# A change to a kernel

A Trainium2 kernel in raw Bass. Each change is traced through the code before it is run; then its result is given, and at the end why.

## The inputs

The reference program's inputs, by name, type and shape:

~~~text
x: float32 [6250, 256]
src: int32 [100000]
dst: int32 [100000]
edge_weight: float32 [100000]
L0_gnn_W_weight: float32 [256, 256]
L0_gnn_W_bias: float32 [256]
L0_ffn_W_ih: float32 [1024, 256]
L0_ffn_W_hh: float32 [1024, 256]
L0_ffn_b_ih: float32 [1024]
L0_ffn_b_hh: float32 [1024]
L0_ffn_W_lin: float32 [2, 256]
L0_ffn_b_lin: float32 [2]
L0_ffn_fw_att: float32 [1, 256]
L0_ffn_bw_att: float32 [1, 256]
~~~

## The kernel

This version passes the check below. Parts that the changes do not touch are left out, as marked.

~~~python
from contextlib import ExitStack
import concourse.bass as bass
from concourse import mybir
N, D, E = 6250, 256, 100000
P = 128
G4 = 4 * D
H = D // 2
EP = 125
EC = E // EP
EMPTY = 64 * P
SEGS, SEGL = 125, 50
NB = SEGL
# ... lines 13 to 21 left out
TIL = tuple(-(-(EP * CC * n + NB * (P - 1)) // P) for n in PORTIONS)
# ... lines 23 to 27 left out
RING = 16
HALF = 8
AHEAD = 4
HOTS = 8
PSR = 4
# ... lines 33 to 38 stand in the diff
OU = 10
EPS = 1e-5
CLOSED = -1.0e4
def build(nc, A, out, slow_sweeps=SEGS - 1, tol=TOL):
    f32, i32, u8 = mybir.dt.float32, mybir.dt.int32, mybir.dt.uint8
# ... lines 44 to 48 left out
    ds = bass.ds
    RMAX = bass.bass_isa.ReduceOp.max
    sup_d = nc.dram_tensor("support_scratch", [N, D], f32).ap()
    rec_d = [nc.dram_tensor(f"record_scratch{p}", [RROWS[p], 2 * BLK], f32).ap() for p in range(2)]
    xp_d = nc.dram_tensor("gate_input_scratch", [SEGL, P, XC], f32).ap()
    with ExitStack() as ctx:
# ... lines 55 to 58 left out
        def sem(name):
            return ctx.enter_context(nc.semaphore(name))
        big_a = sb("big_a", [P, NB, D])
        big_b = sb("big_b", [P, NB, D])
        big_c = sb("big_c", [P, NB, D])
        consts = sb("consts_sb", [P, 5, P])
        ident, iota, before, shift, ones = (consts[:, i, :] for i in range(5))
# ... lines 66 to 74 left out
        w_gnn = sb("w_gnn", [P, 2, D])
        b_gnn = sb("b_gnn", [P, D])
# ... lines 77 to 83 left out
        fw = sb("fw", [P, D])
        bw = sb("bw", [P, D])
# ... lines 86 to 102 left out
        stats = sb("stats", [P, NB, 6])
# ... lines 104 to 127 left out
        src_sb = at(flat_pr, 0, EP, EC, dt=i32)
        dst_sb = at(flat_pr, EC, EP, EC, dt=i32)
        bk = at(flat_pr, 2 * EC, EP, EC, dt=bf16)
        w_sb = at(late, 0, EP, EC)
# ... lines 132 to 150 left out
        masks = [at(flat_a, 0, EP, 25, BB, CC, dt=bf16), at(flat_c, 7296, EP, 10, BB, CC, dt=bf16),
                 at(flat_c, 0, EP, 5, BB, CC, dt=bf16)]
        def mask(k, n):
            home, first = (0, 0) if k < 25 else (1, 25) if k < 35 else (2, 35)
            return masks[home][:, k - first:k - first + n, :, :]
        ring = at(flat_a, 0, P, RING, D)
        slot_h = at(flat_a, 4096, EP, 2, P, CC, dt=bf16)
        col_h = at(flat_a, 6656, EP, 2, NPOS, CC, dt=bf16)
        col_v = at(flat_a, 7296, EP, 2, 6, NPOS, CC, dt=bf16)
        rect = at(flat_a, 11136, P, -(-TMAX // P), 2 * P)
        spread = at(flat_a, 0, CHUNKS, CHUNKS, 2, BB)
        pos_i, slot_i, line_i, grp_i = (at(flat_a, 7296 + i * EC, EP, EC, dt=i32) for i in range(4))
        from_b, row_b = (at(flat_a, 11136 + i * SIDE * GRP * BB, P, SIDE, GRP, BB) for i in range(2))
        pack_i, low_i = (at(flat_a, 7296 + i * TMAX, P, TMAX, dt=i32) for i in range(2))
        act_if = at(flat_c, 4096, P, 2, 2, SEGS)
        prods = at(flat_c, 4600, P, 2, 2, SEGS)
        act_g = at(flat_c, 5100, P, 2, SEGS)
        c_s = at(flat_c, 5350, P, 2, 2, SEGS)
        act_o = at(flat_c, 5850, P, 2, SEGS)
        act_c = at(flat_c, 6100, P, 2, SEGS)
        h_s = at(flat_c, 6350, P, 2, 2, SEGS)
# ... lines 172 to 174 left out
        run, diff, base, t_s, t_o, w_even, w_odd = (late[0:SEGS, i * D:(i + 1) * D] for i in range(7))
        weighed = (w_even, w_odd)
        own = big_a[0:SEGS, :, :]
        x1 = big_b[0:SEGS, :, :]
        gate_in = [pr[:, q, 0:XC].rearrange("p (c k) -> p c k", c=8) for q in range(2)]
        bank = [pb(f"bank{i}", [P, 512]) for i in range(8)]
# ... lines 181 to 183 left out
        load_s = sem("load_sources")
        load_e = sem("load_edges")
        load_x = sem("load_x")
# ... lines 187 to 209 left out
        gi_r = sem("block_rows_staged")
        rec_l = sem("records_loaded")
        turned = sem("records_transposed")
        unpacked = sem("records_unpacked")
        go = sem("gpsimd_may_issue")
# ... lines 215 to 220 stand in the diff
        oh_r = sem("onehot_ready")
        prod = sem("tile_product_done")
        added = sem("tile_added")
        var_r = sem("variance_ready")
        sq = sem("sqrt_done")
# ... lines 226 to 244 left out
        a_o = [sem(f"act_o_done{x}") for x in range(2)]
        a_c = [sem(f"tanh_c_done{x}") for x in range(2)]
        p_r = [sem(f"state_products_ready{x}") for x in range(2)]
        c_r = [sem(f"c_ready{x}") for x in range(2)]
        h_r = [sem(f"h_ready{x}") for x in range(2)]
# ... lines 250 to 260 left out
        o_v = sem("outputs_done")
        segt = sem("segment_totals_ready")
        segp = sem("segment_prefix_done")
        res = sem("result_ready")
# ... lines 265 to 284 stand in the diff
            sp.dma_start(fw[:], A["fw"].partition_broadcast(P)).then_inc(load_w, 16)
            sp.dma_start(bw[:], A["bw"].partition_broadcast(P)).then_inc(load_w, 16)
            for i, name in enumerate(("b_ih", "b_hh", "w_lin")):
                sp.dma_start(rows_8[8 * i:min(8 * i + 8, 20), :], A[name].rearrange("(c p) -> c p", p=P)
                             ).then_inc(load_w, 16)
            def store_support(t, q):
                sp.wait_ge(pr_r, t + 1)
                sp.dma_start(sup_d.rearrange("(k l) f -> k l f", l=SEGL)[:, t, :], pr[0:SEGS, q, 0:D]
# ... lines 293 to 305 left out
            for name, tile in (("w_ih", w_ih), ("w_hh", w_hh)):
                sp.dma_start(tile[:, :, :], A[name].rearrange("(k p) f -> p k f", p=P)).then_inc(load_w, 16)
            load_records(1)
            def store_gate_input(j, l, q):
                sp.wait_ge(xe_r[1], j + 1)
                row = l if isinstance(l, int) else sp.snap(l)
                sp.dma_start(xp_d[ds(row, 1), :, :].rearrange("o p n -> p (o n)"), pr[:, q, 0:XC]).then_inc(st2[q], 16)
            with sp.Fori(0, LEAD // 2) as it:
                for q in range(2):
                    store_gate_input(it * 2 + q, it * 2 + (SEGL - LEAD + q), q)
            with sp.Fori(LEAD // 2, SEGL // 2) as it:
                for q in range(2):
                    store_gate_input(it * 2 + q, it * 2 + (q - LEAD), q)
            def load_gate_input(u, l, q):
# ... lines 320 to 322 left out
                sp.dma_start(pr[:, q, 0:XC], xp_d[ds(row, 1), :, :].rearrange("o p n -> p (o n)")).then_inc(xp_l[q], 16)
            for q in range(2):
                sp.wait_ge(st2[q], 16 * (SEGL // 2))
            with sp.Fori(SEGL // 2, WARM // 2) as it:
                for q in range(2):
                    load_gate_input(it * 2 + q, it * 2 + (q - LEAD), q)
# ... lines 329 to 334 stand in the diff
                with sp.Fori(0, slow_sweeps) as sweep:
# ... lines 336 to 346 stand in the diff
            G.memset(nothing[:, 0:max(RROWS) // P * 2 * BLK], 0.0).then_inc(zeroed, 1)
            pool.wait_ge(rec_zero, 32)
            def add_blocks(p, k, q, rows, earlier_chunks):
                pool.wait_ge(evac, k + 3)
                if not isinstance(earlier_chunks, int) or earlier_chunks > 0:
                    pool.wait_ge(scat[1 - q], earlier_chunks)
                pool.sem_inc(go, 1)
                for g in range(GRP):
                    pool.indirect_dma_start(
                        out=rec_d[p], out_offset=bass.IndirectOffsetOnAxis(ap=rows(g), axis=0),
                        in_=stg_r[:, q, g, :], in_offset=None, compute_op=ALU.add).then_inc(scat[q], 16)
# ... lines 358 to 360 left out
            def gather_half(first, at_tile, q, count):
                pool.wait_ge(gst, at_tile + 1)
                pool.sem_inc(go, 1)
                for j in range(count):
                    s = (first + q * HALF + j) % RING
# ... lines 366 to 377 left out
            with pool.Fori(1, TIL[0] // RING) as it:
# ... lines 379 to 386 left out
            with pool.Fori(0, TIL[1] // RING) as it:
# ... lines 388 to 392 left out
            def output(j, n, q):
                w = weighed[q]
                pool.wait_ge(terms_r, n + 1)
                if not isinstance(n, int) or n > 0:
                    pool.wait_ge(o_v, n)
                G.tensor_tensor(t_s, run, diff, ALU.mult)
                G.tensor_tensor(t_o, w, bw[0:SEGS, :], ALU.mult).then_inc(step_t, 1)
                pool.wait_ge(step_t, n + 1)
                G.tensor_tensor(run, run, w, ALU.add)
                G.tensor_tensor(t_s, t_s, t_o, ALU.subtract).then_inc(step_s, 1)
                pool.wait_ge(step_s, n + 1)
                mine = own[:, ds(j, 1), :].rearrange("k l f -> k (l f)")
                G.tensor_tensor(mine, mine, t_s, ALU.add).then_inc(o_v, 1)
# ... lines 406 to 408 left out
            with pool.Fori(1, SEGL // 2) as it:
# ... lines 410 to 421 left out
        def _(act):
            act.wait_ge(load_c, 32)
            nc.scalar.copy(slot_iota[:], iota.rearrange("p (s o) -> p s o", o=1).broadcast_to([P, P, CC]))
            nc.scalar.copy(chunk_eye[:], ident[0:CHUNKS, 0:CHUNKS]).then_inc(iota_r, 1)
            def sqrt_var(n, nth):
                act.wait_ge(var_r, nth)
                nc.scalar.activation(tmp[0:SEGS, 0:n], var[0:SEGS, 0:n], ACT.Sqrt).then_inc(sq, 1)
            def copy_transposed(t, q, ready, used, out_ready, first=False, at_bank=0):
                act.wait_ge(ready, t + 1)
                if not first:
# ... lines 432 to 434 left out
            sqrt_var(NB, 1)
            for t in range(NB):
                copy_transposed(t, t % 2, xt_p, pj, xt_r, t < 2, 4 + t % 2)
            def stage_gather(tile0, q, count=HALF):
                nc.scalar.copy(stg_g[:, q, 0:count], row_of[:, ds(tile0, count)]).then_inc(gst, 1)
            def stage_rows(k, q, done):
                act.wait_ge(scat[q], done)
                nc.scalar.copy(stg_i[:, q, :], where_b[:, ds(k, 1), :].rearrange("p o g -> p (o g)")).then_inc(gi_r, 1)
# ... lines 443 to 446 left out
            with act.Fori(1, TIL[0] // RING) as it:
# ... lines 448 to 460 left out
            with act.Fori(1, TIL[1] // RING) as it:
# ... lines 462 to 468 left out
            def copy_input(j, q, first=False):
                copy_transposed(j, q, xt_p2, pj2[1], xt_r2, first, 6)
            def seed(u, q, w):
                if not isinstance(u, int) or u >= 2:
                    for x in range(2):
                        act.wait_ge(a_o[x], u - 1)
# ... lines 475 to 477 left out
            def seed_made(u, q, w):
                act.wait_ge(xe_r[0], u + 1)
                act.wait_ge(xe_r[1], u + 1)
                seed(u, q, w)
            def seed_loaded(u, pair, q, w):
                act.wait_ge(xp_l[q], pair * 16 - (SEGL // 2 * 16 - 16))
                seed(u, q, w)
            sqrt_var(LEAD, 2)
# ... lines 486 to 515 stand in the diff
            with act.Fori((LEAD - 2) // 2, MADE // 2 - 1) as it:
                for q in range(2):
                    step(it * 2 + q, q, it * 2 + (q + 3))
                    seed_made(it * 2 + (q + 2), q, 1)
            step(MADE - 2, 0, SEGL - 1)
            seed_made(MADE, 0, 1)
            step(MADE - 1, 1)
            seed_made(MADE + 1, 1, 1)
            with act.Fori(MADE // 2, (WARM - 2) // 2) as it:
# ... lines 525 to 536 stand in the diff
                with act.Fori(0, slow_sweeps) as sweep:
                    u0, m0 = sweep * SEGL + STEPS, sweep * (SEGL // 2) + STEPS // 2
                    for q in range(2):
                        seed_loaded(u0 + q, m0, q, 2)
                    act.sem_inc(ago, 1)
# ... lines 542 to 551 stand in the diff
            def link(ins):
                count[0] += 1
                ins.then_inc(v, 1)
                dve.wait_ge(v, count[0])
# ... lines 556 to 562 stand in the diff
            dve.wait_ge(load_c, 32)
            V.tensor_scalar(band[:], iota[:, 0:2 * CHUNKS], float(CHUNKS - 1), None, ALU.is_equal)
            V.memset(run_c[:, 0:1], 0.0)
            dve.wait_ge(iota_r, 1)
            wide = [EP, SIDE, BB, CC]
            for k in range(0, CHUNKS, SIDE):
                V.tensor_tensor(
                    mask(k, SIDE),
                    bk[:, k * CC:(k + SIDE) * CC].rearrange("p (k o c) -> p k o c", o=1, c=CC).broadcast_to(wide),
                    slot_iota[0:EP, 0:BB, :].rearrange("p (o b) c -> p o b c", o=1).broadcast_to(wide),
                    ALU.is_equal).then_inc(masked, 1)
            V.scalar_tensor_tensor(rank_b[:], ident, float(RANKED), before, ALU.mult, ALU.add)
            link(V.tensor_reduce(sums[:, 0:1], before, AX.X, ALU.add))
            V.tensor_scalar(block_no[:, 1:2], sums[:, 0:1], -1.0, float(2 * P - 1), ALU.mult, ALU.add)
            link(V.tensor_scalar(block_no[:, 0:1], sums[:, 0:1], -1.0, float(P - 1), ALU.mult, ALU.add))
            split = float(PORTIONS[0])
# ... lines 579 to 585 stand in the diff
            link(V.tensor_scalar(val[:, 2, :], part_i, float(P), None, ALU.mult))
            link(V.tensor_scalar(part_i, dst_sb, 7, None, ALU.arith_shift_right))
            V.tensor_scalar(val[:, 4, :], part_i, float(P * P), None, ALU.mult)
            link(V.tensor_copy(val[:, 1, :], w_sb))
            link(V.tensor_tensor(part_f, w_sb, val[:, 1, :], ALU.subtract))
# ... lines 591 to 594 left out
            link(V.tensor_tensor_scan(cum[:, 0:hb], bank[4][0:CHUNKS, 0:hb], w_sb[0:CHUNKS, 0:hb], 0.0,
                                      ALU.add, ALU.bypass))
            link(V.tensor_tensor_scan(cum[:, hb:], bank[5][0:CHUNKS, 0:hb], w_sb[0:CHUNKS, 0:hb],
                                      cum[:, hb - 1:hb], ALU.add, ALU.bypass))
# ... lines 599 to 607 left out
            link(V.tensor_scalar(wi, bank[6][0:CHUNKS, P:P + BB], float(P - 1), None, ALU.add))
            link(V.tensor_scalar(wi, wi, 7, None, ALU.arith_shift_right))
            link(V.tensor_copy(tiles_f, wi))
            link(V.tensor_tensor_scan(ends, tiles_f, tiles_f, 0.0, ALU.add, ALU.bypass))
            V.tensor_copy(pause[:], ones[:, 0:1]).then_inc(ends_r, 1)
            link(V.tensor_tensor(runs_f, ends, tiles_f, ALU.subtract))
            link(V.scalar_tensor_tensor(wi, runs_f, float(P), bank[6][0:CHUNKS, 0:BB], ALU.mult, ALU.add))
# ... lines 615 to 618 left out
            link(V.scalar_tensor_tensor(wi, runs_f, float(BLK - 1), cnt, ALU.add, ALU.add))
            link(V.tensor_scalar(wi, wi, 4, None, ALU.arith_shift_right))
            link(V.tensor_copy(cnt, wi))
            link(V.tensor_tensor_scan(first_b, cnt, cnt, 0.0, ALU.add, ALU.bypass))
            link(V.tensor_tensor(first_b, first_b, cnt, ALU.subtract))
            link(V.tensor_tensor(row_d, row_d, first_b, ALU.subtract))
            link(V.scalar_tensor_tensor(runs_f, first_b, float(BLK), runs_f, ALU.mult, ALU.add))
            link(V.tensor_tensor(runs_f, runs_f, run_c[:, 0:BB], ALU.subtract))
            per = [CHUNKS, BB, CC]
            link(V.tensor_tensor(base_i.rearrange("k (b c) -> k b c", c=CC), cum.rearrange("k (b c) -> k b c", c=CC),
                                 runs_f.rearrange("k (b o) -> k b o", o=1).broadcast_to(per), ALU.add))
# ... lines 630 to 639 left out
            def take_ranks(k):
                x = 2 * (k % 2)
                dve.wait_ge(rank_p, k + 1)
                for y in range(2):
                    ins = V.tensor_reduce(
                        posf2[y][:, k * CC:(k + 1) * CC],
                        bank[x + y][0:EP, 0:hb].rearrange("p (b c) -> p c b", c=CC), AX.X, ALU.max)
# ... lines 647 to 663 left out
            for k in range(0, CHUNKS, SIDE):
                V.tensor_tensor(
                    spread[:, k:k + SIDE, :, :].rearrange("p k x b -> p k (x b)"),
                    several(block_c[:].rearrange("p x b -> p (x b)"), SIDE),
                    ident[0:CHUNKS, k:k + SIDE].rearrange("p (k o) -> p k o", o=1).broadcast_to(
                        [CHUNKS, SIDE, 2 * BB]), ALU.mult).then_inc(spread_r, 1)
            LINKS = 9
            def moments(at, slot):
                V.bn_stats(stats[0:SEGS, slot, :], x1[:, at, :])
            def variances(n, at, then):
                then(V.memset(pause[:], 0.0))
                def rows(a):
                    return a[0:SEGS, 0:n]
                even, odd = stats[0:SEGS, 0:n, 1], stats[0:SEGS, 0:n, 4]
                V.tensor_tensor(rows(var), stats[0:SEGS, 0:n, 2], stats[0:SEGS, 0:n, 5], ALU.add)
                V.tensor_tensor(rows(tmp), even, odd, ALU.add)
                then(V.tensor_tensor(rows(sums), even, odd, ALU.subtract))
                V.tensor_scalar(mean[0:SEGS, at:at + n], rows(tmp), 0.5, None, ALU.mult)
                then(V.tensor_tensor(rows(sums), rows(sums), rows(sums), ALU.mult))
                then(V.scalar_tensor_tensor(rows(var), rows(sums), D / 4.0, rows(var), ALU.mult, ALU.add))
                V.tensor_scalar(rows(var), rows(var), 1.0 / D, EPS, ALU.mult, ALU.add).then_inc(var_r, 1)
            def scales(n, at, nth, then):
                def rows(a):
                    return a[0:SEGS, 0:n]
                dve.wait_ge(sq, nth)
                dve.sem_inc(dgo, 1)
                then(V.reciprocal(rows(sums), rows(tmp)))
                then(V.tensor_tensor(rows(tmp), rows(sums), rows(sums), ALU.mult))
                then(V.tensor_tensor(rows(tmp), rows(tmp), rows(var), ALU.mult))
                then(V.tensor_scalar(rows(tmp), rows(tmp), -0.5, 1.5, ALU.mult, ALU.add))
                then(V.tensor_tensor(rstd[0:SEGS, at:at + n], rows(sums), rows(tmp), ALU.mult))
            def normalise(t, q, row, ready, free, first=False):
                if not first:
                    dve.wait_ge(free, t - 1)
                V.tensor_scalar(xn[0:SEGS, q:q + 1, :], x1[:, ds(row, 1), :], mean[0:SEGS, ds(row, 1)],
                                rstd[0:SEGS, ds(row, 1)], ALU.subtract, ALU.mult).then_inc(ready, 1)
            def evacuate_support(t, q, first=False):
                dve.wait_ge(pj, t + 1)
                if not first:
                    dve.wait_ge(st0[q], 16 * (t // 2))
                V.tensor_tensor(pr[0:SEGS, q, 0:D], bank[6 + q][0:SEGS, 0:D], b_gnn[0:SEGS, :], ALU.add
                                ).then_inc(pr_r, 1)
            def rows_of_blocks(i):
# ... lines 707 to 711 left out
                numbers = block_no[:].rearrange("p (o g w) -> p o g w", o=1, w=1).broadcast_to(shape)
                link(V.tensor_tensor(from_b, numbers, got[:, :, 0:1, :].broadcast_to(shape), ALU.is_ge))
                ins = V.tensor_tensor(row_b, from_b, got[:, :, 1:2, :].broadcast_to(shape), ALU.mult)
# ... lines 715 to 717 left out
                V.tensor_tensor(where_b[:, i * SIDE:(i + 1) * SIDE, :], from_b[:, :, :, 0],
                                several(block_no[:], SIDE), ALU.add).then_inc(where_r, 1)
            def build(k, q):
                dve.wait_ge(permed, k + 1)
                s = slot_b[:, ds(k * CC, CC)]
                c = col_b[:, ds(k * CC, CC)]
                V.tensor_tensor(col_h[:, q, :, :], several(c, NPOS), slot_iota[0:EP, 0:NPOS, :], ALU.is_equal
                                ).then_inc(col_r, 1)
                V.tensor_tensor(slot_h[:, q, :, :], several(s, P), slot_iota[0:EP, :, :], ALU.is_equal)
                dve.wait_ge(col_r, k + 1)
                shape = [EP, 6, NPOS, CC]
                V.tensor_tensor(
                    col_v[:, q, :, :, :],
                    col_h[:, q, :, :].rearrange("p (o n) c -> p o n c", o=1).broadcast_to(shape),
                    val[:, :, ds(k * CC, CC)].rearrange("p k (o c) -> p k o c", o=1).broadcast_to(shape),
                    ALU.mult).then_inc(built, 1)
            def copy_records(k, q, done):
# ... lines 735 to 738 left out
                for g in range(GRP):
                    ins = V.tensor_reduce(stg_r[:, q, g, :].rearrange("p (r v) -> p v r", v=2), got[:, g],
                                          AX.X, ALU.add)
                ins.then_inc(evac, 1)
            def unpack(p):
# ... lines 744 to 747 left out
                    ins = V.tensor_copy(pack_i[:, i:i + n], bank[i // 512][:, 0:n])
                    V.tensor_copy(w_of[:, a + i:a + i + n], bank[2 + i // 512][:, 0:n])
                link(ins)
                V.tensor_scalar(low_i[:, 0:T], pack_i[:, 0:T], P - 1, None, ALU.bitwise_and)
                link(V.tensor_scalar(pack_i[:, 0:T], pack_i[:, 0:T], 7, None, ALU.arith_shift_right))
# ... lines 753 to 759 stand in the diff
            dve.sem_inc(permed, 2)
            dve.sem_inc(evac, 2)
            dve.sem_inc(added, PSR)
            build(0, 0)
# ... lines 764 to 766 left out
            scales(NB, 0, 1, link)
# ... lines 768 to 788 left out
            def onehot(t, s):
                dve.wait_ge(prod, t + (RING - HOTS + 1))
                V.tensor_scalar(oneh[:, s % HOTS, 0:SEGS], iota[:, 0:SEGS], src_of[:, ds(t, 1)], w_of[:, ds(t, 1)],
                                ALU.is_equal, ALU.mult).then_inc(oh_r, 1)
            def add_tile(t, s, at):
                dve.wait_ge(prod, t + (RING + 1))
                dve.wait_ge(added, t + PSR)
                V.tensor_tensor(at, at, bank[4 + s % PSR][0:SEGS, 0:D], ALU.add).then_inc(added, 1)
            def blocks(t, n):
                dve.reg_load(regs[0:n], table[0:1, ds(t, n)])
                return [dve.snap(r, min_val=0, max_val=(NB - 1) * D) for r in regs[0:n]]
            def tiles(p, t, offset, n):
                vals = blocks(t, n)
                for j in range(n):
# ... lines 803 to 805 left out
                    add_tile(t + j, s, acc[0:SEGS, ds(vals[j], D)])
            K0 = PORTIONS[0]
            def portion(p):
# ... lines 809 to 812 left out
                with dve.Fori(0, whole) as it:
# ... lines 814 to 827 left out
            def row_of_input(j):
                return j + (SEGL - LEAD) if j < LEAD else j - LEAD
            def normalise_input(j, q, row, first=False):
                normalise(j, q, row, xn_r2, xt_p2, first)
            def take_input(j, q, first=False):
                for x in range(2):
                    dve.wait_ge(pj2[x], j + 1)
                    if not first:
                        dve.wait_ge(seeded[x], j - 1)
                        dve.wait_ge(st2[q], j * 8 - q * 8)
                    b = bias[:, 4 * x:4 * x + 4].rearrange("p (c o) -> p c o", o=1).broadcast_to([P, 4, SEGS])
                    V.tensor_tensor(gate_in[q][:, 4 * x:4 * x + 4, 2:XW],
                                    bank[4 + x][:, 0:4 * SEGS].rearrange("p (c k) -> p c k", c=4), b, ALU.add
                                    ).then_inc(xe_r[x], 1)
            for i in range(LEAD):
                moments(SEGL - LEAD + i, i)
            variances(LEAD, SEGL - LEAD, link)
            dve.wait_ge(load_w, 16 * 8)
            V.memset(h_s[:, 0, 0, :], 0.0).then_inc(h_r[0], 1)
            V.memset(h_s[:, 0, 1, :], 0.0).then_inc(h_r[1], 1)
            V.memset(c_s[:, 0, :, :], 0.0)
            dve.wait_ge(small_t, 1)
# ... lines 850 to 885 stand in the diff
                    dve.wait_ge(o_v, n - 1)
                h = bank[7][0:SEGS, 0:2 * (P + 1)].rearrange("k (x f) -> k x f", x=2)[:, :, 0:P]
                V.tensor_scalar(gate[:, q:q + 1], bank[7][0:SEGS, P:P + 1], b_gap[:, 0:1], None, ALU.is_gt
                                ).then_inc(gate_r, 1)
                V.scalar_tensor_tensor(own[:, ds(j, 1), :].rearrange("k l (x f) -> k (l x) f", x=2), h, 2.0,
                                       x1[:, ds(j, 1), :].rearrange("k l (x f) -> k (l x) f", x=2), ALU.mult, ALU.add)
# ... lines 892 to 902 stand in the diff
                    take_input(it * 2 + (q + 2), q)
                    normalise_input(it * 2 + (q + 4), q, it * 2 + (q + 4 - LEAD))
            for q in range(2):
                chain(SEGL - 4 + q, q)
                take_input(SEGL - 2 + q, q)
            V.tensor_tensor(diff, fw[0:SEGS, :], bw[0:SEGS, :], ALU.subtract)
            V.memset(run, 0.0).then_inc(begun, 1)
# ... lines 910 to 913 left out
            V.tensor_tensor(back[1][:, 0:1], cols_8[:, 19:20], cols_8[:, 17:18], ALU.subtract).then_inc(anew, 1)
            with dve.Fori(SEGL // 2 - 1, WARM // 2) as it:
                for q in range(2):
                    chain(it * 2 + q, q)
# ... lines 918 to 930 stand in the diff
            link(V.tensor_tensor(gap[:, 1, :, :], c_s[:, 0, :, 0:SEGS - 1], start[:, 1, :, 1:SEGS], ALU.subtract))
# ... lines 932 to 942 stand in the diff
                    dve.wait_ge(h_r[1], u0 + (sweep + 1))
                    V.tensor_copy(gap[:, 0, :, :], h_s[:, 0, :, 0:SEGS - 1])
                    V.tensor_copy(gap[:, 1, :, :], c_s[:, 0, :, 0:SEGS - 1]).then_inc(kept, 1)
                    dve.wait_ge(kept, sweep + 1)
                    V.memset(run, 0.0)
                    V.memset(h_s[:, 0, :, 0:1], 0.0)
                    V.memset(c_s[:, 0, :, 0:1], 0.0)
                    V.tensor_copy(c_s[:, 0, :, 1:SEGS], gap[:, 1, :, :])
# ... lines 951 to 979 stand in the diff
            hb = BB * CC // 2
            for k in range(CHUNKS):
                if k % SIDE == 0:
                    pe.wait_ge(masked, k // SIDE + 1)
                m = mask(k, 1).rearrange("p k b c -> p (k b c)")
                for y in range(2):
                    ins = mm(bank[4 + y][0:CHUNKS, 0:hb], band[0:EP, CHUNKS - 1 - k:2 * CHUNKS - 1 - k],
# ... lines 987 to 990 left out
            mm(bank[6][0:CHUNKS, 0:BB], earlier, cnt, start=True, stop=True)
            mm(bank[6][0:CHUNKS, P:P + BB], same, cnt, start=True, stop=True).then_inc(runs, 1)
            pe.wait_ge(ends_r, 1)
            mm(bank[7][0:NB, 0:2], ends[:, 0:NB], leader, start=True, stop=True).then_inc(ends_t, 1)
            pe.wait_ge(base_r, 1)
            def ranks(k):
# ... lines 997 to 1000 left out
                pick = chunk_eye[:, k:k + 1].broadcast_to([CHUNKS, EP])
                for y in range(2):
                    part = slice(y * hb, (y + 1) * hb)
                    mm(bank[x + y][0:EP, 0:hb], rank_b[0:EP, 0:EP], m[:, part], start=True, stop=False)
                    mm(bank[x + y][0:EP, 0:hb], pick, low_b[:, part], start=False, stop=False)
                    ins = mm(bank[x + y][0:EP, 0:hb], pick, high_b[:, part], start=False, stop=True)
                ins.then_inc(rank_p, 1)
            for k in range(CHUNKS):
                ranks(k)
                if k == 0:
                    pe.wait_ge(ge_done, 1)
                    one = band[0:NB, CHUNKS - 1:CHUNKS]
                    mm(bank[4][0:1, 0:512], one, tile_ge[:, 0:512], start=True, stop=True)
                    mm(bank[5][0:1, 0:TILES - 512], one, tile_ge[:, 512:TILES], start=True, stop=True
                       ).then_inc(table_s, 1)
            for i in range(CHUNKS // SIDE):
# ... lines 1017 to 1019 left out
                mm(bank[6 + i % 2][:, 0:SIDE * 2 * BB], ones[0:CHUNKS, :],
                   spread[:, i * SIDE:(i + 1) * SIDE, :, :].rearrange("p k x b -> p (k x b)"), start=True, stop=True
                   ).then_inc(wide_p, 1)
            def transpose_rows(t, q, ready, copied, done, first=False, at_bank=0):
                pe.wait_ge(ready, t + 1)
                if not first:
                    pe.wait_ge(copied, t - 1)
# ... lines 1027 to 1030 left out
            def project_support(t, q, first=False):
                pe.wait_ge(xt_r, t + 1)
                if not first:
                    pe.wait_ge(pr_r, t - 1)
                for k in range(2):
                    ins = mm(bank[6 + q][0:SEGS, 0:D], xt[:, q, k, 0:SEGS], w_gnn[:, k, :], start=k == 0, stop=k == 1)
                ins.then_inc(pj, 1)
            def permute(k, q):
                pe.wait_ge(built, k + 1)
                pe.wait_ge(evac, k + 1)
                for c in range(CC):
                    ins = mm(bank[q][:, 0:6 * NPOS], slot_h[:, q, :, c],
# ... lines 1043 to 1056 left out
            pe.sem_inc(prod, RING)
# ... lines 1058 to 1066 left out
            def tile(t, s, nth):
                pe.wait_ge(oh_r, t + 1)
                pe.wait_ge(gat[s % RING], nth * 16)
# ... lines 1070 to 1102 left out
            def project_input(j, q, first=False):
                pe.wait_ge(xt_r2, j + 1)
                for x in range(2):
                    if not first:
                        pe.wait_ge(xe_r[x], j)
                    for c in range(4):
                        g = (4 * x + c) * P
                        for k in range(2):
                            ins = mm(bank[4 + x][:, c * SEGS:(c + 1) * SEGS], w_ih[:, k, g:g + P],
                                     xt[:, q, k, 0:SEGS], start=k == 0, stop=k == 1)
                    ins.then_inc(pj2[x], 1)
            def recur(u, q, extra=0):
                def product(k, x, c):
                    g = (4 * x + c) * P
                    return mm(bank[2 * q + x][:, c * SEGS:(c + 1) * SEGS], w_hh[:, k, g:g + P], h_s[:, q, k, :],
# ... lines 1118 to 1120 left out
                pe.wait_ge(h_r[0], u + (extra + 1))
# ... lines 1122 to 1125 left out
                pe.wait_ge(h_r[1], u + (extra + 1))
# ... lines 1127 to 1134 left out
            def turn_back(n, q):
                if not isinstance(n, int) or n > 0:
                    pe.wait_ge(terms_r, n)
                mm(bank[7][0:SEGS, 0:P + 1], h_s[:, q, 0, :], back[0], start=True, stop=True)
                mm(bank[7][0:SEGS, P:2 * P + 1], h_s[:, q, 1, :], back[1], start=False, stop=True,
# ... lines 1140 to 1145 left out
            with pe.Fori(0, SEGL // 2 - 2) as it:
# ... lines 1147 to 1155 left out
            with pe.Fori(SEGL // 2 - 1, WARM // 2) as it:
# ... lines 1157 to 1159 left out
            recur(WARM, 0)
            recur(WARM + 1, 1)
            turn_back(0, 1)
            with pe.Fori(1, SEGL // 2) as it:
                recur(it * 2 + WARM, 0)
                turn_back(it * 2 - 1, 0)
                recur(it * 2 + (WARM + 1), 1)
                turn_back(it * 2, 1)
# ... lines 1168 to 1173 stand in the diff
                with pe.Fori(0, slow_sweeps) as sweep:
                    u0, n0 = sweep * SEGL + STEPS, sweep * SEGL + SEGL
                    recur(u0, 0, sweep + 1)
                    recur(u0 + 1, 1, sweep + 1)
                    turn_back(n0, 1)
                    pe.sem_inc(pgo, 1)
                    with pe.Fori(1, SEGL // 2) as it:
                        u, n = sweep * SEGL + it * 2 + STEPS, sweep * SEGL + it * 2 + SEGL
                        recur(u, 0, sweep + 1)
                        turn_back(n - 1, 0)
                        recur(u + 1, 1, sweep + 1)
                        turn_back(n, 1)
# ... lines 1186 to 1194 stand in the diff
    from concourse.bass_utils import run_bass_kernel_spmd as run
    def gates_first(a):
        parts = a.reshape(4, 2, H, *a.shape[1:])
        return parts[[2, 0, 1, 3]].swapaxes(0, 1).reshape(a.shape)
    def edges(name, empty):
        laid = np.full(EP * EC, empty, a[name].dtype)
# ... lines 1201 to 1206 left out
    consts[2] = np.triu(np.ones((P, P)), 1)
    consts[3] = np.eye(P, k=1)
    consts[4] = 1.0
    arrays = {
        "x": a["x"], "src": edges("src", EMPTY), "dst": edges("dst", 0), "edge_weight": edges("edge_weight", 0),
# ... lines 1212 to 1214 left out
        "w_lin": a["L0_ffn_W_lin"].reshape(2 * D), "b_lin": a["L0_ffn_b_lin"],
        "fw": a["L0_ffn_fw_att"].reshape(D), "bw": a["L0_ffn_bw_att"].reshape(D),
# ... lines 1217 to 1222 left out
    out = nc.dram_tensor("out", (N, D), mybir.dt.float32, kind="ExternalOutput").ap()
    build(nc, aps, out)
    r = run(nc, [arrays], core_ids=[0])
    return r.results[0]["out"]
~~~

## The check

Each version is built for the chip and then run in the instruction-level simulator with its race detector on. The run must end, and the outputs must be finite and agree with the reference within bounds. A version can fail by a data race, a semaphore race, a deadlock, NaN or inf, wrong values, a read of memory that it has not written, or a refusal by the build. The simulator fills memory that was never written with NaN and refuses most reads of bytes that still belong to an earlier tile.

## Change 1, to the kernel above

~~~diff
--- before.py
+++ after.py
@@ -33,6 +33,7 @@
 WARM = 64
 FIFTIETH, FRACTION = 5243, 18
 LEAD = WARM - SEGL
+STATS = 8
 XW = SEGS + 2
 XC = 8 * XW
 TOL = 2.0 ** -19
@@ -215,6 +216,7 @@
         dgo = sem("vector_may_loop")
         pgo = sem("tensor_may_loop")
         ago = sem("scalar_may_loop")
+        sgo = sem("sync_may_end")
         gst = sem("gather_rows_staged")
         gat = [sem(f"gathered{i}") for i in range(RING)]
         ends_r = sem("bucket_ends_ready")
@@ -265,20 +267,31 @@
         out_s = sem("result_stored")
         block = ctx.enter_context(nc.Block())
         STEPS = WARM + SEGL
+        STORES = SEGL // OU * 32
+        def homes(x, far):
+            if far:
+                return (bank[4][:, x * 2 * SEGS:(x + 1) * 2 * SEGS].rearrange("p (c k) -> p c k", c=2),
+                        bank[5 + x][:, 0:SEGS])
+            return act_if[:, x, :, :], act_o[:, x, :]
         def scattered(n, q):
             return 2 * 16 * ((n + 1 - q) // 2)
+        PARTS = ((0, 112), (112, SEGS))
         @block.sync
         def _(sp):
-            sp.dma_start(src_sb, A["src"].rearrange("(p c) -> p c", p=EP)).then_inc(load_s, 16)
+            def load_edges_of(tile, name, loaded):
+                for a, b in PARTS:
+                    sp.dma_start(tile[a:b, :], A[name].rearrange("(p c) -> p c", p=EP)[a:b, :]).then_inc(loaded, 16)
+            load_edges_of(src_sb, "src", load_s)
             sp.dma_start(consts[:], A["consts"].rearrange("k p f -> p k f")).then_inc(load_c, 16)
-            sp.dma_start(w_sb, A["edge_weight"].rearrange("(p c) -> p c", p=EP)).then_inc(load_e, 16)
-            sp.dma_start(dst_sb, A["dst"].rearrange("(p c) -> p c", p=EP)).then_inc(load_e, 16)
+            load_edges_of(w_sb, "edge_weight", load_e)
+            load_edges_of(dst_sb, "dst", load_e)
             sp.dma_start(tile_iota, A["tile_iota"][0:TMAX].partition_broadcast(NB)).then_inc(load_c, 16)
             sp.wait_ge(zeroed, 1)
             for p in range(2):
                 sp.dma_start(rec_d[p].rearrange("(p a) k -> p (a k)", p=P),
                              nothing[:, 0:RROWS[p] // P * 2 * BLK]).then_inc(rec_zero, 16)
-            sp.dma_start(x1, A["x"].rearrange("(k l) f -> k l f", l=SEGL)).then_inc(load_x, 16)
+            for a, b in PARTS:
+                sp.dma_start(x1[a:b, :, :], A["x"].rearrange("(k l) f -> k l f", l=SEGL)[a:b, :, :]).then_inc(load_x, 16)
             sp.dma_start(w_gnn[:, :, :], A["w_gnn"].rearrange("(k p) f -> p k f", p=P)).then_inc(load_g, 16)
             sp.dma_start(b_gnn[:], A["b_gnn"].partition_broadcast(P)).then_inc(load_g, 16)
             sp.dma_start(b_lin[:], A["b_lin"].partition_broadcast(SEGS)).then_inc(load_w, 16)
@@ -329,6 +342,13 @@
             with sp.Fori(WARM // 2, STEPS // 2) as it:
                 for q in range(2):
                     load_gate_input(it * 2 + q, it * 2 + (q - WARM), q)
+            def store_result(nth):
+                for i in range(SEGL // OU):
+                    sp.wait_ge(res, nth * (SEGL // OU) + i + 1)
+                    for a, b in PARTS:
+                        sp.dma_start(out.rearrange("(k l) f -> k l f", l=SEGL)[a:b, i * OU:(i + 1) * OU, :],
+                                     own[a:b, i * OU:(i + 1) * OU, :]).then_inc(out_s, 16)
+            store_result(0)
             sp.wait_ge(flg, 1)
             ok = sp.value_load(flag[0:1, 0:1], min_val=0, max_val=1)
             with sp.If(ok == 0):
@@ -336,11 +356,10 @@
                     with sp.Fori(0, SEGL // 2) as it:
                         for q in range(2):
                             load_gate_input(sweep * SEGL + it * 2 + (STEPS + q), it * 2 + q, q)
-            for i in range(SEGL // OU):
-                sp.wait_ge(res, i + 1)
-                sp.dma_start(out.rearrange("(k l) f -> k l f", l=SEGL)[:, i * OU:(i + 1) * OU, :],
-                             own[:, i * OU:(i + 1) * OU, :]).then_inc(out_s, 16)
-            sp.wait_ge(out_s, 16 * (SEGL // OU))
+                store_result(1)
+                sp.wait_ge(out_s, STORES * 2)
+                sp.sem_inc(sgo, 1)
+            sp.wait_ge(out_s, STORES)
         @block.gpsimd
         def _(pool):
             G = nc.gpsimd
@@ -486,30 +505,40 @@
             copy_input(0, 0, True)
             copy_input(1, 1, True)
             copy_input(2, 0)
-            sqrt_var(SEGL - LEAD, 3)
             act.preload_act_table_set("sigmoid_and_others")
             act.wait_ge(bits, 1)
             seed_made(0, 0, 0)
             seed_made(1, 1, 0)
-            def gates(u, q, x):
+            def gates(u, q, x, far):
                 g = bank[2 * q + x]
+                i_f, o_g = homes(x, far)
                 act.wait_ge(g_r[x], u + 1)
-                nc.scalar.activation(act_if[:, x, :, :], g[:, SEGS:3 * SEGS].rearrange("p (c k) -> p c k", c=2),
+                nc.scalar.activation(i_f, g[:, SEGS:3 * SEGS].rearrange("p (c k) -> p c k", c=2),
                                      ACT.Sigmoid).then_inc(a_if[x], 1)
                 nc.scalar.activation(act_g[:, x, :], g[:, 0:SEGS], ACT.Tanh).then_inc(a_g[x], 1)
-                nc.scalar.activation(act_o[:, x, :], g[:, 3 * SEGS:4 * SEGS], ACT.Sigmoid).then_inc(a_o[x], 1)
+                nc.scalar.activation(o_g, g[:, 3 * SEGS:4 * SEGS], ACT.Sigmoid).then_inc(a_o[x], 1)
             def tanh_c(u, q, x):
                 act.wait_ge(c_r[x], u + 1)
                 nc.scalar.activation(act_c[:, x, :], c_s[:, 1 - q, x, :], ACT.Tanh).then_inc(a_c[x], 1)
-            def step(u, q, copied=None):
-                gates(u, q, 0)
+            def step(u, q, copied=None, far=False):
+                gates(u, q, 0, far)
                 tanh_c(u, q, 0)
-                gates(u, q, 1)
+                gates(u, q, 1, far)
                 if copied is not None:
                     copy_input(copied, 1 - q)
                 tanh_c(u, q, 1)
             MADE = SEGL - 2
-            with act.Fori(0, (LEAD - 2) // 2) as it:
+            with act.Fori(0, STATS // 2) as it:
+                for q in range(2):
+                    step(it * 2 + q, q, it * 2 + (q + 3))
+                    seed_made(it * 2 + (q + 2), q, 0)
+            step(STATS, 0, STATS + 3)
+            sqrt_var(SEGL - LEAD, 3)
+            act.preload_act_table_set("sigmoid_and_others")
+            seed_made(STATS + 2, 0, 0)
+            step(STATS + 1, 1, STATS + 4)
+            seed_made(STATS + 3, 1, 0)
+            with act.Fori(STATS // 2 + 1, (LEAD - 2) // 2) as it:
                 for q in range(2):
                     step(it * 2 + q, q, it * 2 + (q + 3))
                     seed_made(it * 2 + (q + 2), q, 0)
@@ -525,12 +554,15 @@
                 for q in range(2):
                     step(it * 2 + q, q)
                     seed_loaded(it * 2 + (q + 2), it + 1, q, 1)
-            with act.Fori((WARM - 2) // 2, STEPS // 2 - 1) as it:
-                for q in range(2):
-                    step(it * 2 + q, q)
+            for q in range(2):
+                step(WARM - 2 + q, q)
+                seed_loaded(WARM + q, WARM // 2, q, 2)
+            with act.Fori(WARM // 2, STEPS // 2 - 1) as it:
+                for q in range(2):
+                    step(it * 2 + q, q, far=True)
                     seed_loaded(it * 2 + (q + 2), it + 1, q, 2)
             for q in range(2):
-                step(STEPS - 2 + q, q)
+                step(STEPS - 2 + q, q, far=True)
             act.wait_ge(flg, 1)
             ok = act.value_load(flag[0:1, 0:1], min_val=0, max_val=1)
             with act.If(ok == 0):
@@ -542,10 +574,10 @@
                     with act.Fori(0, SEGL // 2 - 1) as it:
                         u, m = sweep * SEGL + it * 2 + STEPS, sweep * (SEGL // 2) + it + STEPS // 2
                         for q in range(2):
-                            step(u + q, q)
+                            step(u + q, q, far=True)
                             seed_loaded(u + (q + 2), m + 1, q, 2)
                     for q in range(2):
-                        step(u0 + (SEGL - 2 + q), q)
+                        step(u0 + (SEGL - 2 + q), q, far=True)
         @block.vector
         def _(dve):
             count = [0]
@@ -556,7 +588,7 @@
             V = nc.vector
             def several(a, n):
                 return a.rearrange("p (o c) -> p o c", o=1).broadcast_to([a.shape[0], n, a.shape[1]])
-            dve.wait_ge(load_s, 16)
+            dve.wait_ge(load_s, 32)
             link(V.tensor_scalar(bk_i, src_sb, float(FIFTIETH), None, ALU.mult))
             link(V.tensor_scalar(slot_of, bk_i, FRACTION, None, ALU.arith_shift_right))
             link(V.scalar_tensor_tensor(bk, slot_of, -float(SEGL), src_sb, ALU.mult, ALU.add))
@@ -579,7 +611,7 @@
             link(V.tensor_scalar(first_p, block_no[0:CHUNKS, 0:1], split, None, ALU.is_lt))
             link(V.tensor_scalar(same, iota[0:CHUNKS, 0:CHUNKS], split, first_p, ALU.is_lt, ALU.is_equal))
             link(V.tensor_tensor(earlier, same, before[0:CHUNKS, 0:CHUNKS], ALU.mult))
-            dve.wait_ge(load_e, 32)
+            dve.wait_ge(load_e, 64)
             dve.wait_ge(rec_zero, 32)
             link(V.tensor_copy(val[:, 0, :], slot_of))
             link(V.tensor_scalar(part_i, dst_sb, P - 1, None, ALU.bitwise_and))
@@ -753,7 +785,7 @@
                 V.tensor_copy(row_of[:, a:a + T], pack_i[:, 0:T]).then_inc(unpacked, 1)
                 link(V.tensor_copy(src_of[:, a:a + T], low_i[:, 0:T]))
                 dve.wait_ge(unpacked, p + 1)
-            dve.wait_ge(load_x, 16)
+            dve.wait_ge(load_x, 32)
             for b in range(NB):
                 moments(b, b)
             variances(NB, 0, link)
@@ -850,36 +882,24 @@
             link(V.tensor_copy(cols_8[:], bank[7][:, 0:20]))
             V.tensor_tensor(bias[:], cols_8[:, 0:8], cols_8[:, 8:16], ALU.add)
             scales(LEAD, SEGL - LEAD, 2, link)
-            first_rest = 0
-            def more_moments(n):
-                for i in range(first_rest, first_rest + n):
-                    moments(i, i)
-                return first_rest + n
             normalise_input(0, 0, row_of_input(0), True)
             normalise_input(1, 1, row_of_input(1), True)
-            first_rest = more_moments(4)
             normalise_input(2, 0, row_of_input(2))
-            first_rest = more_moments(8)
             take_input(0, 0, True)
             normalise_input(3, 1, row_of_input(3))
-            first_rest = more_moments(10)
             take_input(1, 1, True)
-            first_rest = more_moments(SEGL - LEAD - first_rest)
-            variances(SEGL - LEAD, 0, link)
-            scales(SEGL - LEAD, 0, 3, link)
-            def chain(u, q):
+            def chain(u, q, far=False):
                 for x in range(2):
+                    i_f, o_g = homes(x, far)
+                    kept_c = i_f[:, 1, :] if far else prods[:, x, 1, :]
                     dve.wait_ge(a_if[x], u + 1)
-                    V.tensor_tensor(prods[:, x, 1, :], c_s[:, q, x, :], act_if[:, x, 1, :], ALU.mult)
+                    V.tensor_tensor(kept_c, i_f[:, 1, :], c_s[:, q, x, :], ALU.mult)
                     dve.wait_ge(a_g[x], u + 1)
-                    V.tensor_tensor(prods[:, x, 0, :], act_g[:, x, :], act_if[:, x, 0, :], ALU.mult
-                                    ).then_inc(p_r[x], 1)
+                    V.tensor_tensor(prods[:, x, 0, :], i_f[:, 0, :], act_g[:, x, :], ALU.mult).then_inc(p_r[x], 1)
                     dve.wait_ge(p_r[x], u + 1)
-                    V.tensor_tensor(c_s[:, 1 - q, x, :], prods[:, x, 0, :], prods[:, x, 1, :], ALU.add
-                                    ).then_inc(c_r[x], 1)
+                    V.tensor_tensor(c_s[:, 1 - q, x, :], kept_c, prods[:, x, 0, :], ALU.add).then_inc(c_r[x], 1)
                     dve.wait_ge(a_c[x], u + 1)
-                    V.tensor_tensor(h_s[:, 1 - q, x, :], act_o[:, x, :], act_c[:, x, :], ALU.mult
-                                    ).then_inc(h_r[x], 1)
+                    V.tensor_tensor(h_s[:, 1 - q, x, :], o_g, act_c[:, x, :], ALU.mult).then_inc(h_r[x], 1)
             def terms(n, j, q):
                 dve.wait_ge(back_r, n + 1)
                 if not isinstance(n, int) or n >= 2:
@@ -892,11 +912,27 @@
                 dve.wait_ge(gate_r, n + 1)
                 V.tensor_scalar(weighed[q].rearrange("k (x f) -> k x f", x=2), h, gate[:, q:q + 1], None, ALU.mult
                                 ).then_inc(terms_r, 1)
-            with dve.Fori(0, (LEAD - 4) // 2) as it:
+            rest = SEGL - LEAD
+            def moments_of(first, n):
+                for i in range(n):
+                    V.bn_stats(stats[0:SEGS, ds(first + i, 1), :].rearrange("p o k -> p (o k)"),
+                               x1[:, ds(first + i, 1), :].rearrange("p o f -> p (o f)"))
+            with dve.Fori(0, STATS // 2) as it:
                 for q in range(2):
                     chain(it * 2 + q, q)
                     take_input(it * 2 + (q + 2), q)
                     normalise_input(it * 2 + (q + 4), q, it * 2 + (q + 4 + SEGL - LEAD))
+                    moments_of(it * (2 * (rest // STATS)) + q * (rest // STATS), rest // STATS)
+            for i in range(rest // STATS * STATS, rest):
+                moments(i, i)
+            variances(rest, 0, link)
+            chain(STATS, 0)
+            take_input(STATS + 2, 0)
+            normalise_input(STATS + 4, 0, row_of_input(STATS + 4))
+            chain(STATS + 1, 1)
+            take_input(STATS + 3, 1)
+            normalise_input(STATS + 5, 1, row_of_input(STATS + 5))
+            scales(rest, 0, 3, link)
             with dve.Fori((LEAD - 4) // 2, SEGL // 2 - 2) as it:
                 for q in range(2):
                     chain(it * 2 + q, q)
@@ -918,13 +954,13 @@
             dve.wait_ge(h_r[1], WARM + 1)
             V.tensor_copy(start[:, 0, :, :], h_s[:, 0, :, :])
             V.tensor_copy(start[:, 1, :, :], c_s[:, 0, :, :])
-            chain(WARM, 0)
-            chain(WARM + 1, 1)
+            chain(WARM, 0, True)
+            chain(WARM + 1, 1, True)
             terms(0, 0, 0)
             with dve.Fori(1, SEGL // 2) as it:
-                chain(it * 2 + WARM, 0)
+                chain(it * 2 + WARM, 0, True)
                 terms(it * 2 - 1, it * 2 - 1, 1)
-                chain(it * 2 + (WARM + 1), 1)
+                chain(it * 2 + (WARM + 1), 1, True)
                 terms(it * 2, it * 2, 0)
             dve.wait_ge(h_r[1], STEPS + 1)
             V.tensor_tensor(gap[:, 0, :, :], h_s[:, 0, :, 0:SEGS - 1], start[:, 0, :, 1:SEGS], ALU.subtract)
@@ -932,11 +968,25 @@
             V.tensor_reduce(gmax[:], gap.rearrange("p s x k -> p (s x k)"), AX.X, ALU.max,
                             apply_absolute_value=True).then_inc(gapd, 1)
             terms(SEGL - 1, SEGL - 1, 1)
+            def finish(nth):
+                dve.wait_ge(segp, nth + 1)
+                link(V.tensor_tensor(base, bank[5][0:SEGS, D:2 * D], bw[0:SEGS, :], ALU.mult))
+                link(V.tensor_tensor(t_s, bank[5][0:SEGS, 0:D], diff, ALU.mult))
+                link(V.tensor_tensor(base, base, t_s, ALU.add))
+                for i in range(SEGL // OU):
+                    part_o = own[:, i * OU:(i + 1) * OU, :]
+                    V.tensor_tensor(part_o, part_o, base.rearrange("k (o f) -> k o f", o=1).broadcast_to(
+                        [SEGS, OU, D]), ALU.add).then_inc(res, 1)
+            dve.wait_ge(o_v, SEGL)
+            dve.sem_inc(segt, 1)
+            finish(0)
             dve.wait_ge(gapa, 1)
             V.tensor_scalar(flag[:], gall[0:1, :], tol, None, ALU.is_le).then_inc(flg, 1)
             dve.wait_ge(flg, 1)
             ok = dve.value_load(flag[0:1, 0:1], min_val=0, max_val=1)
             with dve.If(ok == 0):
+                dve.wait_ge(out_s, STORES)
+                dve.sem_inc(dgo, 1)
                 with dve.Fori(0, slow_sweeps) as sweep:
                     u0, n0 = sweep * SEGL + STEPS, sweep * SEGL + SEGL
                     dve.wait_ge(o_v, n0)
@@ -951,29 +1001,20 @@
                     for x in range(2):
                         V.tensor_copy(h_s[:, 0, x, 1:SEGS], gap[:, 0, x, :]).then_inc(h_r[x], 1)
                     dve.wait_ge(h_r[1], u0 + (sweep + 2))
-                    chain(u0, 0)
-                    chain(u0 + 1, 1)
+                    chain(u0, 0, True)
+                    chain(u0 + 1, 1, True)
                     terms(n0, 0, 0)
                     dve.sem_inc(dgo, 1)
                     with dve.Fori(1, SEGL // 2) as it:
                         u, n = sweep * SEGL + it * 2 + STEPS, sweep * SEGL + it * 2 + SEGL
-                        chain(u, 0)
+                        chain(u, 0, True)
                         terms(n - 1, it * 2 - 1, 1)
-                        chain(u + 1, 1)
+                        chain(u + 1, 1, True)
                         terms(n, it * 2, 0)
                     terms(n0 + (SEGL - 1), SEGL - 1, 1)
                 dve.wait_ge(o_v, SEGL * (slow_sweeps + 1))
-                dve.sem_inc(dgo, 1)
-            dve.wait_ge(o_v, SEGL)
-            dve.sem_inc(segt, 1)
-            dve.wait_ge(segp, 1)
-            V.tensor_tensor(base, bank[5][0:SEGS, D:2 * D], bw[0:SEGS, :], ALU.mult)
-            link(V.tensor_tensor(t_s, bank[5][0:SEGS, 0:D], diff, ALU.mult))
-            link(V.tensor_tensor(base, base, t_s, ALU.add))
-            for i in range(SEGL // OU):
-                part_o = own[:, i * OU:(i + 1) * OU, :]
-                V.tensor_tensor(part_o, part_o, base.rearrange("k (o f) -> k o f", o=1).broadcast_to([SEGS, OU, D]),
-                                ALU.add).then_inc(res, 1)
+                dve.sem_inc(segt, 1)
+                finish(1)
         @block.tensor
         def _(pe):
             mm = nc.tensor.matmul
@@ -1168,6 +1209,11 @@
             for x in range(2):
                 pe.wait_ge(h_r[x], STEPS + 1)
             turn_back(SEGL - 1, 0)
+            def prefix(nth):
+                pe.wait_ge(segt, nth + 1)
+                mm(bank[5][0:SEGS, 0:D], before[0:SEGS, 0:SEGS], run, start=True, stop=True)
+                mm(bank[5][0:SEGS, D:2 * D], ones[0:SEGS, 0:SEGS], run, start=True, stop=True).then_inc(segp, 1)
+            prefix(0)
             pe.wait_ge(flg, 1)
             ok = pe.value_load(flag[0:1, 0:1], min_val=0, max_val=1)
             with pe.If(ok == 0):
@@ -1186,9 +1232,7 @@
                     for x in range(2):
                         pe.wait_ge(h_r[x], u0 + (sweep + SEGL + 2))
                     turn_back(n0 + (SEGL - 1), 0)
-            pe.wait_ge(segt, 1)
-            mm(bank[5][0:SEGS, 0:D], before[0:SEGS, 0:SEGS], run, start=True, stop=True)
-            mm(bank[5][0:SEGS, D:2 * D], ones[0:SEGS, 0:SEGS], run, start=True, stop=True).then_inc(segp, 1)
+                prefix(1)
 def kernel(**inputs):
     import numpy as np
     import concourse.bacc as bacc
~~~

### Trace

1. Hunks in order.
   - `STATS = 8` and semaphore `sgo`.
   - `STORES = 160`. `homes`: when far, gates i and f sit in bank 4 and gate o in bank 5+x. `PARTS` is 0:112 and 112:125.
   - SP: src, edge_weight, dst and x loads become two DMAs each.
   - SP: `store_result(0)` precedes the flag; `store_result(1)` and `sgo` sit inside the If.
   - ACT: `sqrt_var(SEGL - LEAD, 3)` moves behind step 8, the lead loop is cut, and `far` is set from step 64.
   - DVE: waits become load_s 32, load_e 64, load_x 32.
   - DVE: `chain` takes homes, and moments of the 36 remaining rows move into the loop (stats, x1, var, tmp, sums).
   - DVE: `finish(0)` before the flag, `finish(1)` inside the If (bank 5, base, t_s, own, res, segt, segp).
   - PE: `prefix(0)` before the flag, `prefix(1)` inside the If.

2. Do split loads still cover what their waits claim? src gives 2×16 = 32, and DVE waits `load_s, 32`. edge_weight and dst give four DMAs, 64, and DVE waits 64. x gives 32, and DVE waits 32. Each wait is for the full total, so a partial count from one DMA cannot meet it. 112+13 = 125 rows, covering EP and SEGS. Closed for the printed waits.

3. ACT lead loop, LEAD = 14. Trips 0..3 run steps 0..7, copy inputs 3..10 and seed 2..9. Then step 8 copies 11, sqrt, seed 10, step 9 copies 12, seed 11. `Fori(5, 6)` runs steps 10 and 11, copies 13 and 14, and seeds 12 and 13. The next loop begins at 6. Parities: `copy_input(copied, 1 - q)` puts 11 in slot 1 and 12 in slot 0. Nothing is skipped or repeated.

4. DVE lead loop. Trips 0..3 run chains 0..7, inputs 2..9, and normalise 4..11 at rows 40..47. Moments: rest = 36 and rest//STATS = 4, so first = it*8+q*4. Trip 0 covers 0..7, trip 2 covers 16..23, and trip 3 ends at 31. The static loop does 32..35. All 36 slots are written before `variances(rest, 0, link)`, whose first act is a linked memset of `pause`, a wait behind the bn_stats. Then chain 8, input 10, normalise 12 (row 48), chain 9, input 11, normalise 13 (row 49). The old loop from `(LEAD - 4) // 2` = 5 continues at chain 10 and normalises 14 at row 0, after `scales` wrote rstd 0..35. Slots 0..13 had been read by `variances(LEAD...)`, whose linked instructions precede the loop. Indices agree.

5. Can the moved sqrt deadlock? ACT reaches it after step 8, whose `tanh_c` needs chain 8. Chain 8 sits after variances and before `scales`, so it does not wait for sq 3. Step 8's copy 11 needs normalise 11, done in trip 3. `seed_made(10...)` needs input 10, issued right after chain 8. Step 9's copy 12 needs normalise 12, also before chain 9. `scales` waits `sq` 3, which ACT gives before step 9. No cycle. Are var and tmp disturbed meanwhile? chain, take_input and normalise touch neither. Input 10 waits st2[0] ≥ 80, five stores for j = 0,2,4,6,8; input 11 waits 88-8 = 80, likewise.

6. Activation tables: the Trainium skill's ScalarE page says that a function missing from the active set gives wrong values without a fault. After the moved sqrt, `preload_act_table_set("sigmoid_and_others")` comes again before Sigmoid and Tanh. The first preload remains before the seeds.

7. Far transition. ACT: steps 62 and 63 near, seeding 64 and 65; `Fori(32, 56)` runs 64..111 far; then 112 and 113 far. DVE: near chains through 63, then 64, 65 and 66..113 far. Slow sweeps are far on both engines. Producers and consumers agree on the home.

8. Bank 4 is shared by both halves, columns 0:250 and 250:500. Can ACT write half 1 while DVE reads half 0? The skill's PSUM page says two engines on one bank and quadrant collide whatever the columns. ACT order is gates(0), `tanh_c(u, q, 0)`, gates(1). The tanh waits `c_r[0]` ≥ u+1, incremented by the add reading `kept_c`, the last DVE touch of bank 4 for half 0. So half 1 is written afterwards. In reverse, gates(u+1, 0) follows tanh_c(u, q, 1), which waits `c_r[1]`. DVE itself enters only after `a_if[x]`, and ACT's next two writes go to SBUF and bank 5+x. Closed by the c_r waits.

9. Banks 5 and 6. DVE reads bank 5 for h of half 0 while ACT writes gate o of half 1 into bank 6: different banks. ACT writes bank 5 again at u+1 after `g_r[0]` ≥ u+2. PE's recur waits `h_r[0]`, incremented by that DVE read, before finishing that product. Bank 6 is the same through h_r[1] and g_r[1]. DVE's read waits `a_c`, later than o in ACT's FIFO queue. Earlier users: take_input of 4 and 5 ends at input 49, and `seed_made(49)` waited xe_r 50; ACT itself read the transposes in bank 6.

10. Operands: each chain instruction has one PSUM input and one SBUF input, and the PSUM output `kept_c` is exactly in place. ACT writes 250 and 125 columns, within a 512-column bank. If the banks are fp32, as 512 columns per 2 KiB implies, writes are 4-byte. Legal.

11. Finish before the flag. DVE waits o_v 50, incs segt; PE waits segt 1, writes bank 5; DVE waits segp 1. Last ACT and DVE uses of bank 5 lie behind the h_r waits before PE's last turn_back. The two start=True products are both complete without accumulation, so clearing bits does no harm. DVE reads bank 5 under links, then incs flg, and ACT's slow writes wait flg. If Pool's last output came after its flag wait there would be a cycle; lines 406–421 are left out, and the printed lines do not show one.

12. Slow path. SP's five pairs give 160, and DVE waits `out_s, STORES` before terms rewrites own. `run` is reset after segp. segt reaches 2, PE prefix(1), segp 2, res 6..10, then out_s 320. `terms` rebuilds own from x1, so the first finish's addition does not linger. base and t_s from the first finish are finished with, through res and out_s. `link` counts: finish(1) is the last user, so an untaken If leaves no unmet count. `sgo` is incremented and no printed line waits for it, which can block nobody.

13. No fault follows from the printed lines. The riskiest new access is ACT's write of half 1 into bank 4 beside DVE's half 0, closed by `act.wait_ge(c_r[x], u + 1)` in `tanh_c`. What remains uncertain is the left-out Pool tail and the build's handling of dynamically indexed bn_stats. The forecast is a pass.

Verdict before the run: it passes the check (chance of passing: 82 in 100).

### Result

The version passed the check. It also gave the right result on a Trainium2 chip.

## Why change 1 passed

A near version failed with a data race:

~~~text
RaceCondition: Single-core race (core 0)
WRITE(stats) without proper synchronization with prior op WRITE(stats) which is DVE instruction #2500, but this WRITE is only synchronized with DVE instructions through #2494.
Prior Instruction I-3913 : DVE BNStats out=[dt.float32@stats_set:R[DVE_tmp_3926][[300, 125], [1, 6]]] in=[dt.float32@big_b_set:R[DVE_tmp_3920][[12800, 125], [1, 256]]] 
Current Instruction I-3960 : DVE BNStats out=[dt.float32@stats_set+192:[[300, 125], [1, 6]]] in=[dt.float32@big_b_set+8192:[[12800, 125], [1, 256]]] 
~~~

From that version to this one:

~~~diff
--- before.py
+++ after.py
@@ -923,5 +923,5 @@
                     take_input(it * 2 + (q + 2), q)
                     normalise_input(it * 2 + (q + 4), q, it * 2 + (q + 4 + SEGL - LEAD))
-                    moments_of(it * (2 * rest // STATS) + q * (rest // STATS), rest // STATS)
+                    moments_of(it * (2 * (rest // STATS)) + q * (rest // STATS), rest // STATS)
             for i in range(rest // STATS * STATS, rest):
                 moments(i, i)
~~~

The place that could most easily have broken is the split of the 36 remaining moments between the DVE loop and the Python loop after it. Here `rest` is 36, `STATS` is 8 and `rest // STATS` is 4. The dynamic start `it * (2 * (rest // STATS)) + q * (rest // STATS)` advances 8 per trip, so four trips write slots 0 to 31 once each. `range(rest // STATS * STATS, rest)` then writes 32 to 35. All 36 slots are disjoint, and the linked `pause` memset in `variances` stands before they are read.

The near version had `2 * rest // STATS`, which Python evaluates as 72 // 8 = 9. Its last trip wrote 27 to 30 and 31 to 34, overlapping the static slots 32 to 34, while slots 8, 17 and 26 were skipped by this pass.

The message fits. The current BNStats is at offset 192 in `stats` and 8192 in `big_b`; in elements these are 32 × 6 and 32 × 256, the static `moments(32, 32)`. The prior BNStats has a register address, likely the loop's write of slot 32. Both are on DVE with no wait between them. The rule, that such overlapping writes on one engine need synchronization, comes from the message. The wrong values from the skipped slots were not run.

The trace in hindsight. The forecast was right. Step 4 decided it: it ran the dynamic start with real numbers (0 to 7, 16 to 23, ending at 31), placed the static part at 32 to 35, and put the linked memset before the reads. The disjoint slots are the property the near version lost; the memset it kept. Step 13 named bank 4 as the riskiest access; the near run shows the slot arithmetic was a live risk as well.

The claim in step 9 about `recur`, and the doubt in step 11 about the Pool tail, rest partly on left-out lines. The pass settles step 13's doubt about building dynamically indexed bn_stats. It does not show whether the slow sweeps ran.

To carry over. When unrolled work is moved into a loop with a static remainder, evaluate the stride with the language's own operator precedence and list the slots of the last trip beside the remainder. Here a floor taken after doubling gives 9 where one taken before it gives 8, and the stride of 9 made unsynchronized writes overlap.
